# A change to a kernel

A Trainium2 kernel in Tile. Each change is traced through the code before it is run; then its result is given, and at the end why.

## The inputs

From the reference program:

~~~python
kernel_name = 'mk_adj_preln_d1_adj_768_0c56ca'
def setup_inputs(seed: int = 0):
    np.random.seed(seed)
    _w = jnp.asarray
    def _rec_inputs():
        import jax
        import jax.numpy as jnp
        _gk = jax.random.key(seed)
        x = -0.0001538 + 1 * jax.random.normal(jax.random.fold_in(_gk, 1), (128, 128, 768), jnp.float32)
        _a = jax.random.bernoulli(jax.random.fold_in(_gk, 2), 0.125, (128, 128, 128))
        _af = _a.astype(jnp.float32)
        _af = _af * jax.random.uniform(jax.random.fold_in(_gk, 3), (128, 128, 128), jnp.float32, 0.05, 0.999992)
        adj = _af
        return x, adj
    x, adj = _rec_inputs()
    def _L0_gnn_setup():
        import jax, jax.numpy as jnp
        import numpy as np
        B, N, D, H = (8, 1024, 768, 12)
        HD = D // H
        def _split_heads(x):
            b, n, _ = x.shape
            return x.reshape(b, n, H, HD).transpose(0, 2, 1, 3)
        key = jax.random.key(seed)
        ks = jax.random.split(key, 10)
        input_graph = jax.random.normal(ks[0], (B, N, D), dtype=jnp.float32)
        u = jax.random.uniform(ks[1], (B, N, N), dtype=jnp.float32)
        keep = jax.random.uniform(ks[2], (B, N, N)) < 0.15
        adj = jnp.where(keep, u, 0.0)
        s = 1.0 / np.sqrt(D)
        Wq = jax.random.normal(ks[3], (D, D), dtype=jnp.float32) * s
        bq = jnp.zeros((D,), dtype=jnp.float32)
        Wk = jax.random.normal(ks[4], (D, D), dtype=jnp.float32) * s
        bk = jnp.zeros((D,), dtype=jnp.float32)
        Wv = jax.random.normal(ks[5], (D, D), dtype=jnp.float32) * s
        bv = jnp.zeros((D,), dtype=jnp.float32)
        beta = jnp.asarray(0.1, dtype=jnp.float32)
        return {'input_graph': input_graph, 'adj': adj, 'Wq': Wq, 'bq': bq, 'Wk': Wk, 'bk': bk, 'Wv': Wv, 'bv': bv, 'beta': beta}
    _L0_gnn_all = _L0_gnn_setup()
    _L0_gnn_in = {k: v for k, v in _L0_gnn_all.items() if k in ('Wq', 'bq', 'Wk', 'bk', 'Wv', 'bv', 'beta', )}
    del _L0_gnn_all
    return {
        "x": x,
        "adj": adj,
        "L0_gnn_Wq": _L0_gnn_in["Wq"],
        "L0_gnn_bq": _L0_gnn_in["bq"],
        "L0_gnn_Wk": _L0_gnn_in["Wk"],
        "L0_gnn_bk": _L0_gnn_in["bk"],
        "L0_gnn_Wv": _L0_gnn_in["Wv"],
        "L0_gnn_bv": _L0_gnn_in["bv"],
        "L0_gnn_beta": _L0_gnn_in["beta"],
    }
~~~

## The kernel

This version passes the check below. Parts that the changes do not touch are left out, as marked.

~~~python
import math
from collections import deque
from contextlib import ExitStack
import concourse.bass as bass
import concourse.tile as tile
from concourse import mybir
from concourse.masks import make_identity
from concourse._compat import with_exitstack
F32 = mybir.dt.float32
I32 = mybir.dt.int32
U8 = mybir.dt.uint8
AF = mybir.ActivationFunctionType
ALU = mybir.AluOpType
AX = mybir.AxisListType
P = 128
HEADS = 12
GRP = 4
EPS = 1e-5
MASKED = -9000000000000000.0
SCORE_CAP = 60.0
BIAS_CAP = 20.0
SUM_CAP = 1e15
TINY = 1e-30
# ... lines 24 to 37 left out
):
    nc = tc.nc
    keep = ctx.enter_context(tc.tile_pool(name="keep", bufs=1))
    bad = keep.tile([1, 1], I32, name="bad")
# ... lines 42 to 46 left out
PRODUCTS = (
# ... lines 48 to 63 left out
SUMS_A = (
# ... lines 65 to 68 left out
SUMS_B = (
# ... lines 70 to 76 left out
PREPARED = (
# ... lines 78 to 82 left out
SC_AT = 1
WARM = 13
ZORDER = (1, 0, 3, 5, 2, 7, 10, 6, 11, 13, 4, 9, 14, 8, 12)
QORDER = (4, 0, 1, 8, 2, 3, 5, 6, 7, 10, 9, 11, 13, 12, 14)
LORDER = (1, 4, 0, 8, 5, 2, 10, 3, 6, 7, 13, 9, 11, 12, 14)
ORDER = {"qk0": ZORDER, "v": ZORDER, "qk1": QORDER}
RING = 5
RESIDENT = (3, 8, 12, 16, 20, 25, 29, 33, 35, 38, 41)
SPOT = ("S7", "S0", "S5", "S14", "S11", "S6", "S1", "S9", "S10", "S2")
LAG = {("v", 8): 4, ("v", 12): 4, ("qk1", 11): 4}
ZONES = (5, 1, 2, 3, 4, 0, 6)
LEFT = (6, 2, 1, 4, 3, 5, 0)
RIGHT = (3, 4, 2, 0, 1, 5, 6)
@with_exitstack
def direct(ctx, tc, x, adj, wq, bq, wk, bk, wv, bv, beta, out, bad):
    nc = tc.nc
    B, N, D = x.shape
    HD = D // HEADS
    NC = D // P
    NG = B // GRP
    W = GRP * N
    H2 = W // 2
    VH = D // 2
    VE = HD + 1
    ISCALE = math.sqrt(HD)
    SQ = 32
    NB = P // SQ
    QD = D // NB
    assert N == P and 2 * HD == P and B % GRP == 0 and W == 512 and NC == 6 and GRP == 4
    const = ctx.enter_context(tc.tile_pool(name="const", bufs=1))
    work = ctx.enter_context(tc.tile_pool(name="work", bufs=4))
    stat = ctx.enter_context(tc.tile_pool(name="stat", bufs=4))
    dram = ctx.enter_context(tc.tile_pool(name="dram", bufs=1, space=bass.MemoryType.DRAM))
    psum = ctx.enter_context(tc.tile_pool(name="psum", bufs=1, space=bass.MemoryType.PSUM))
    pairs = deque(psum.tile([P, 2, W], F32, name=f"pair{i}") for i in range(4))
    take, give = pairs.popleft, pairs.append
    xg, xp, A, full, wide, biasT, vt, qk = {}, {}, {}, {}, {}, {}, {}, {}
    RAW = NC * 6 * P
    sbig = const.tile([P, 2 * RAW + 2 * D + 2 * P], F32, name="sbig")
    def flat(lo, hi):
        return sbig[:, lo:hi]
    def block(i):
        return flat(7 * P * i, 7 * P * (i + 1)).rearrange("p (z n) -> p z n", n=P)
    spare = 7 * P * (len(SPOT) + 1)
    row_home = flat(spare, spare + D)
    def home_x(G, r):
        if (G, r) in ((0, 0), (1, 1)):
            t = flat(2 * RAW, 2 * RAW + 2 * D).rearrange("p (m f) -> p m f", f=QD)
        else:
            t = work.tile([P, 2 * NB, QD], F32, tag="x", name=f"x_{G}_{r}", bufs=1)
        xp[G, r] = t
        for g in range(2):
            xg[G, 2 * r + g] = t[:, g * NB:(g + 1) * NB, :]
        return t
    def load_x(G, r):
        home_x(G, r)
        src = x[G * GRP + 2 * r:G * GRP + 2 * r + 2].rearrange("g (b i) (a f) -> a i (g b) f", i=SQ, a=NB)
        for a in range(NB):
            nc.sync.dma_start(xp[G, r][a * SQ:(a + 1) * SQ], src[a])
    home_x(0, 0)
    for g in range(2):
        t = xg[0, g]
        for h, engine in enumerate((nc.sync, nc.scalar)):
            rows = slice(h * HD, (h + 1) * HD)
# ... lines 147 to 151 left out
    nhalf = const.tile([P, 1], F32, name="nhalf")
    nc.gpsimd.memset(nhalf, -0.5)
    ones = const.tile([P, P], F32, name="ones")
    nc.gpsimd.memset(ones, 1.0)
    tiny = const.tile([P, 1], F32, name="tiny")
    nc.gpsimd.memset(tiny, TINY)
    beta_s = const.tile([P, 1], F32, name="beta_s")
    NS = 2 * NG + 1
    seen = const.tile([P, NS], F32, name="seen")
    over = const.tile([P, NS + 24], F32, name="over")
    nc.gpsimd.memset(seen, 0.0)
    vring = [const.tile([P, 2 * GRP, VE], F32, name=f"v{i}") for i in range(6)]
# ... lines 164 to 166 left out
    for name, w in (("q", wq), ("k", wk), ("v", wv)):
        rows_of[name] = w.rearrange("(a c j) n -> a j c n", a=NB, j=SQ)
    def load_cols(engine, t, name, at, chunks=slice(0, NC)):
        for a in range(NB):
            engine.dma_start(t[a * SQ:(a + 1) * SQ], rows_of[name][a][:, chunks, at:at + t.shape[-1]])
    def name_raw(u, v):
        for k in range(3):
            for j in range(3):
                wt[f"qk{u}", f"B{k}{j}"] = v[:, 2 * k:2 * k + 2, :, j]
    def raw_qk(u, t, parts, engines=(nc.sync, nc.sync)):
        v = t.rearrange("p (c i j n) -> p c i j n", c=NC, i=2, j=3)
        for lo, hi in parts:
            for i, name in enumerate(("q", "k")):
                load_cols(engines[i], v[:, :, i, lo:hi].rearrange("p c j n -> p c (j n)"), name, (lo + 3 * u) * P)
        name_raw(u, v)
    def raw_qk1_piece(at):
        v = flat(0, RAW).rearrange("p (c i n) -> p c i n", c=NC, i=2)
        a, i = at // 2, at % 2
        nc.sync.dma_start(v[a * SQ:(a + 1) * SQ, :, i], rows_of[("q", "k")[i]][a][:, :, 3 * P:6 * P])
        if not at:
            name_raw(1, flat(0, RAW).rearrange("p (c i j n) -> p c i j n", c=NC, i=2, j=3))
    def raw_v():
        t = flat(RAW, RAW + NC * 4 * P).rearrange("p (c n) -> p c n", c=NC)
        own = flat(RAW + NC * 4 * P, 2 * RAW).rearrange("p (c n) -> p c n", c=NC)
        load_cols(nc.sync, t, "v", 0)
        load_cols(nc.sync, own, "v", 4 * P)
        for k in range(3):
            for j in range(3):
                b = t[:, :, j * 2 * P:(j + 1) * 2 * P] if j < 2 else own
                wt["v", f"B{k}{j}"] = b[:, 2 * k:2 * k + 2].rearrange("p c (i n) -> p c i n", i=2)
    sequence = [(sl, n) for sl in ("qk0", "v", "qk1") for n in ORDER[sl]]
    resident = {key: const.tile([P, 7, P], F32, name=f"res_{key[0]}_{key[1]}") for key in (sequence[at] for at in RESIDENT)}
    kept, tz = {}, {}
    made_in = [0]
    def quarters(t):
        return t[:, 0:6].rearrange("p (c z) n -> p c z n", c=2)[:, :, 0:2]
    def prepare(sl):
        def home(name):
            n = [i for i, p in enumerate(PRODUCTS) if p[1] == name][0]
            if (sl, n) in resident:
                return resident[sl, n]
            made_in[0] += sl != "qk1"
            if sl != "qk1" and made_in[0] % 8 in (2, 5, 7):
                t = work.tile([P, 2, W], F32, tag="e", name=f"prep_{sl}_{n}", bufs=3)
                return t.rearrange("p i w -> p (i w)")[:, 0:7 * P].rearrange("p (z n) -> p z n", n=P)
            return work.tile([P, 7, P], F32, tag="T", name=f"prep_{sl}_{n}", bufs=RING)
        def rest(n, t, b11, b12, b22, b=None):
            nc.vector.tensor_tensor(t[:, 6], b12, b11, ALU.subtract)
            nc.vector.tensor_tensor(t[:, 2], b22, b12, ALU.add)
            if b is not None:
                nc.gpsimd.tensor_copy(t[:, 0:2], b[:, 0])
                nc.gpsimd.tensor_copy(t[:, 3], b[:, 1, 0])
            nc.gpsimd.tensor_tensor(t[:, 4], t[:, 1], t[:, 6], ALU.add)
            nc.gpsimd.tensor_tensor(t[:, 5], t[:, 0], t[:, 4], ALU.subtract)
            if (sl, n) not in resident:
                k = kept[sl, n] = dram.tile([P, 7, P], F32, name=f"kept_{sl}_{n}")
                nc.sync.dma_start(k, t)
        made = {}
        def sums(name):
            for out, a, b, sign in SUMS_B:
                if out == name:
                    if out not in made:
                        made[out] = home(out)
                    at = [quarters(made[q]) if q in made else wt[sl, q] for q in (a.strip("-"), b)]
                    op = ALU.add if sign > 0 else ALU.subtract
                    if a[0] == "-":
                        nc.vector.scalar_tensor_tensor(quarters(made[out]), at[0], -1.0, at[1], op0=ALU.mult, op1=op)
                    else:
                        nc.vector.tensor_tensor(quarters(made[out]), at[0], at[1], op)
        def finish(name):
            n = [i for i, p in enumerate(PRODUCTS) if p[1] == name][0]
            if name in made:
                t = made[name]
                rest(n, t, t[:, 3], t[:, 4], t[:, 1])
            else:
                t, b = home(name), wt[sl, name]
                rest(n, t, b[:, 1, 0], b[:, 1, 1], b[:, 0, 1], b)
        steps = []
        for first, then_finish in PREPARED:
            for name in first:
                steps.append(lambda name=name: sums(name))
            for name in then_finish:
                steps.append(lambda name=name: finish(name))
        return steps
    def order_of(G, sl):
        return LORDER if G == NG - 1 and sl == "qk1" else ORDER[sl]
# ... lines 253 to 255 left out
    def load_T():
        if nt[0] < len(ring):
            G, sl, n = ring[nt[0]]
            nt[0] += 1
            t = tz[G, sl, n] = work.tile([P, 7, P], F32, tag="T", name=f"T_{G}_{sl}_{n}", bufs=RING)
            nc.sync.dma_start(t, kept[sl, n])
# ... lines 262 to 265 left out
    tables = const.tile([P, 1], F32, name="tables")
    loaded = nc.scalar.activation(tables, nhalf, AF.Relu)
    beta_c = const.tile([P, 1], F32, name="beta_c")
    nc.scalar.dma_start(beta_c, beta[None, :].to_broadcast([P, 1]))
    bqk = const.tile([P, 3, NC], F32, name="bqk")
    bqk_rows = work.tile([2 * NC, P], F32, tag="xo", name="bqk_rows", bufs=3)
    nc.scalar.dma_start(bqk_rows[0:NC], bq.rearrange("(c p) -> c p", p=P))
    nc.scalar.dma_start(bqk_rows[NC:2 * NC], bk.rearrange("(c p) -> c p", p=P))
    bv_b = const.tile([P, D], F32, name="bv_b")
    st, pm, rstd, shift = {}, {}, {}, {}
    def stats(G, g):
        if G not in st:
            st[G] = work.tile([P, GRP * NB, nc.vector.BN_STATS_DIM], F32, tag="xo", name=f"st_{G}", bufs=3)
        for b in range(NB):
            nc.vector.bn_stats(st[G][:, g * NB + b, :], xg[G, g][:, b, :])
    def halves(G, lo, hi, n):
        return st[G].rearrange("p b (h m) -> p b h m", h=2)[:, lo:hi, :, n]
    def moments_1(G, lo, hi):
        n = hi - lo
        bank = pm[G, lo, "bank"] = take()
        pm[G, lo] = bank[:, 0, 0:4 * n].rearrange("p (s b h) -> p s b h", s=2, h=2)
        for q in range(0, P, HD):
            nc.tensor.matmul(pm[G, lo][q:q + HD, 0], mean8.rearrange("p a i -> p (a i)")[:, q:q + HD],
                             halves(G, lo, hi, 1), start=True, stop=True)
        mean = stat.tile([P, n], F32, tag="mean", name=f"mean_{G}_{lo}", bufs=1)
        nc.vector.tensor_reduce(mean, pm[G, lo][:, 0], AX.X, ALU.add)
        d = stat.tile([P, n, 2], F32, tag="dev", name=f"dev_{G}_{lo}", bufs=1)
        nc.vector.tensor_tensor(d, halves(G, lo, hi, 1), mean[:, :, None].to_broadcast([P, n, 2]), ALU.add)
        nc.vector.tensor_tensor(d, d, d, ALU.mult)
        nc.vector.scalar_tensor_tensor(d, halves(G, lo, hi, 2), 2.0 / QD, d, op0=ALU.mult, op1=ALU.add)
        return mean, d
    def moments_2(G, lo, hi, mean, d):
        n = hi - lo
        for q in range(0, P, HD):
            nc.tensor.matmul(pm[G, lo][q:q + HD, 1], mean8.rearrange("p a i -> p (a i)")[:, q:q + HD], d,
                             start=True, stop=True)
        ve = stat.tile([P, n], F32, tag="ve", name=f"ve_{G}_{lo}", bufs=1)
        nc.vector.tensor_reduce(ve, pm[G, lo][:, 1], AX.X, ALU.add)
        give(pm[G, lo, "bank"])
        nc.vector.tensor_scalar(ve, ve, -1.0, EPS, op0=ALU.mult, op1=ALU.add)
        r = stat.tile([P, n], F32, tag="rstd", name=f"rstd_{G}_{lo}", bufs=1)
        nc.gpsimd.tensor_tensor(r, ve, nhalf.to_broadcast([P, n]), ALU.pow)
        t = stat.tile([P, n], F32, tag="shift", name=f"shift_{G}_{lo}", bufs=1)
        shifted = nc.gpsimd.tensor_tensor(t, mean, r, ALU.mult)
        for b in range(lo, hi):
            rstd[G, b], shift[G, b] = r[:, b - lo:b - lo + 1], t[:, b - lo:b - lo + 1]
        return shifted
    rows = {}
    def row_at(G, g):
        if G > 2:
            return row_home
        name = ("A01", "A02", "A00")[g % 3]
        home_A(1, name)
        return wide[1, name].rearrange("p z n -> p (z n)")[:, 0:D]
    def load_row(G, g):
        nc.sync.dma_start(row_at(G, g), x[G * GRP + g])
    def row_stats(G, g):
        if g == 0:
            rows[G] = stat.tile([P, 3, GRP], F32, tag="strow", name=f"strow_{G}", bufs=1)
        s = rows[G]
        row = row_at(G, g)
        nc.scalar.activation(row, row, AF.Copy, accum_out=s[:, 0, g:g + 1])
        nc.scalar.mul(s[:, 1, g:g + 1], s[:, 0, g:g + 1], -1.0 / D)
        nc.scalar.activation(row, row, AF.Square, bias=s[:, 1, g:g + 1], accum_out=s[:, 2, g:g + 1])
    def row_moments(G, first=5, then=8):
        ve = stat.tile([P, GRP], F32, tag="verow", name=f"verow_{G}", bufs=1)
        nc.vector.tensor_scalar(ve, rows[G][:, 2], 1.0 / D, EPS, op0=ALU.mult, op1=ALU.add)
        mean = rows[G][:, 1]
        t = stat.tile([P, 2, GRP], F32, tag="row2", name=f"row2_{G}", bufs=1)
        def powers():
            nc.gpsimd.tensor_tensor(t[:, 0], ve, nhalf.to_broadcast([P, GRP]), ALU.pow)
            nc.gpsimd.tensor_tensor(t[:, 1], mean, t[:, 0], ALU.mult)
        later(powers, 2)
        to = stat.tile([P, NB, 2, GRP], F32, tag="block2", name=f"block2_{G}", bufs=1)
        turned = dram.tile([SQ, NB, 2 * GRP], F32, name=f"turned_{G}")
        later(lambda: nc.sync.dma_start(turned.rearrange("i b s -> b i s"), t.rearrange("p s g -> p (s g)")), first)
        later(lambda: nc.sync.dma_start(to.rearrange("p b s g -> p (b s g)"),
                                        turned.rearrange("i b s -> i (b s)")[None].to_broadcast([NB, SQ, NB * 2 * GRP])), then)
        for g in range(GRP):
            for b in range(NB):
                rstd[G, g * NB + b], shift[G, g * NB + b] = to[:, b, 0, g:g + 1], to[:, b, 1, g:g + 1]
    def norm(G, g, lo=0, hi=NB):
        for b in range(lo, hi):
            t = xg[G, g][:, b, :]
            n = g * NB + b
            nc.scalar.activation(t, t, AF.Relu, bias=shift[G, n], scale=rstd[G, n])
    def home_A(G, name):
        if (G, name) in wide:
            return A[G, name]
        t = wide[G, name] = work.tile([P, 2 * GRP, P], F32, tag=name, name=f"{name}_{G}", bufs=1 + (name[1] == "0"))
        full[G, name] = t[:, 0:7]
        A[G, name] = t[:, GRP:2 * GRP].rearrange("p (c g) n -> p c (g n)", c=2)
        return A[G, name]
    def to_hT(G, r, k):
        t = home_A(G, f"A{r}{k}")
        src = xp[G, r].rearrange("p m (c j) -> p c m j", c=NC)[:, 2 * k:2 * k + 2]
        return nc.vector.transpose(t.rearrange("p c (m i) -> p c m i", i=SQ), src)
    def sum_acts(G, name):
        _, a, b, sign = [row for row in SUMS_A if row[0] == name][0]
        t = full[G, name] = block(SPOT.index(name))
        nc.vector.tensor_tensor(t, full[G, a], full[G, b], ALU.add if sign > 0 else ALU.subtract)
    def inner(G, name):
        t = wide[G, name]
        e = nc.gpsimd
        e.tensor_tensor(t[:, 0:2], t[:, 7:8].to_broadcast([P, 2, P]), t[:, 5:7], ALU.subtract)
        e.tensor_tensor(t[:, 2], t[:, 6], t[:, 0], ALU.subtract)
        e.tensor_tensor(t[:, 3], t[:, 4], t[:, 2], ALU.subtract)
    def load_adj(G):
        t = work.tile([P, GRP, NB, SQ], F32, tag="adj", name=f"adj_{G}", bufs=1)
        src = adj[G * GRP:(G + 1) * GRP].rearrange("g (b i) (a j) -> a i (g b) j", i=SQ, a=NB)
        for a in range(NB):
            nc.sync.dma_start(t[a * SQ:(a + 1) * SQ].rearrange("p g b j -> p (g b) j"), src[a])
        return t
    turned = {}
    def bias_steps(G):
        raw = turned.pop((G, "raw")).rearrange("p g b j -> p g (b j)")
        t = biasT[G] = work.tile([P, GRP, N], F32, tag="biasT", name=f"biasT_{G}", bufs=2)
        nc.vector.transpose(t, raw)
        trailing.append(lambda: nc.scalar.activation(raw, raw, AF.Square, scale=beta_s, accum_out=seen[:, NG + G:NG + G + 1]))
        yield
        nc.vector.tensor_scalar(raw, t, 0.0, MASKED, op0=ALU.is_le, op1=ALU.mult)
        yield
        nc.vector.scalar_tensor_tensor(t, t, beta_c, raw, op0=ALU.mult, op1=ALU.add)
    banks = {}
    between, deferred, weighing, trailing = deque(), deque(), deque(), deque()
    def later(f, slots=1):
        while len(deferred) < slots:
            deferred.append([])
        deferred[slots - 1].append(f)
    def overdue():
        if deferred:
            for f in deferred.popleft():
                f()
    def turn():
        while between and next(between[0], None) is None:
            between.popleft()
    homes = deque(const.tile([P, 7, P], F32, name=f"home{i}") for i in range(7))
    home_of = {}
    def home_qk(G, sl, r, j, zones=False):
        t = home_of[G, sl, r, j] = homes.popleft()
        return t if zones else t[:, 0:4].rearrange("p (i g) n -> p i (g n)", i=2)
    def leave(*key):
        homes.append(home_of.pop(key))
    def side(G, u, r, j, i, g):
        t = qk[G, f"qk{u}", r, j]
        if t.shape[1] == 2:
            return t[:, i, g * N:(g + 1) * N]
        return t[:, (3, 4, 0, 6)[2 * g + i], :]
    left = {}
    def product_z(G, sl, n):
# ... lines 416 to 424 left out
        for at, z in enumerate(ZONES):
# ... lines 426 to 435 left out
        for (r, j), sign in uses:
# ... lines 437 to 455 left out
            if not left[key]:
                last = order_of(G, sl) is LORDER
                engine = nc.vector if sl == "qk1" and (n == 13 or last and n in (11, 12, 14)) else nc.gpsimd
                later(lambda r=r, j=j, engine=engine: decode(G, sl, r, j, engine), 1 if last else LAG.get((sl, n), 1))
        if n == mine[-1]:
            give(banks.pop(chain))
        yield
    def decode(G, sl, r, j, e=nc.gpsimd):
        t = qk[G, sl, r, j]
        def twice(z):
            return t[:, z:z + 1].to_broadcast([P, 2, P])
# ... lines 467 to 474 left out
        def heads(z):
            return t[:, z].rearrange("p (h d) -> p h d", d=HD)
# ... lines 477 to 484 left out
    es, xo = {}, {}
    def load_xo(G, oc):
        t = xo[G, oc] = work.tile([P, GRP, P], F32, tag="xo", name=f"xo_{G}_{oc}", bufs=3)
        nc.sync.dma_start(t, x[G * GRP:(G + 1) * GRP, :, oc * P:(oc + 1) * P].rearrange("g n d -> n g d"))
    masking = deque()
    def scores(G, u, j):
# ... lines 491 to 493 left out
            keys, queries = (side(G, u, g // 2, j, i, g % 2) for i in (1, 0))
            for i in range(2):
                r = slice(i * HD, (i + 1) * HD)
                for k in range(0, N, HD):
                    nc.tensor.matmul(ps[k:k + HD, i, g * N:(g + 1) * N], keys[r, k:k + HD], queries[r],
                                     start=True, stop=True)
        for r in range(2):
            leave(G, f"qk{u}", r, j)
        def mask():
            e = es[G, oc] = work.tile([P, 2, W], F32, tag="e", name=f"e_{G}_{oc}", bufs=3)
            bias = biasT[G].rearrange("p g n -> p (g n)")[:, None].to_broadcast([P, 2, W])
            nc.vector.scalar_tensor_tensor(e, ps, SCORE_CAP * ISCALE, bias, op0=ALU.min, op1=ALU.add)
            give(ps)
            trailing.append(lambda: nc.scalar.activation(e, e, AF.Exp, scale=1.0 / ISCALE))
        masking.append(mask)
    sums, weighed = {}, {}
    def row_sums(G, oc):
        if G not in sums:
            sums[G] = stat.tile([P, 6, 2, 2, 4], F32, tag="sm", name=f"sm_{G}", bufs=1)
            weighed[G] = 0
        return sums[G][:, oc]
    def weigh(G, oc, pa, o, summed=False):
        n = pa.shape[1]
        t = row_sums(G, oc)
        if not summed:
            nc.vector.tensor_scalar(t[:, 0, 0:n], pa[:, :, :, HD], TINY, None, op0=ALU.max)
        nc.vector.reciprocal(t[:, 1, 0:n], t[:, 0, 0:n])
        weighed[G] += 1
        if weighed[G] == 6:
            last = G == NG - 1
            if last:
                nc.vector.tensor_reduce(seen[:, 2 * NG:2 * NG + 1], sums[G][:, 3:6, :, 0], AX.XYZ, ALU.max)
            nc.vector.tensor_reduce(seen[:, G:G + 1], sums[G][:, 0:3 if last else 6].rearrange(
                "p o i r b -> p (o i r b)"), AX.X, ALU.max)
        def divide():
            for r in range(n):
                for b in range(4):
                    nc.scalar.activation(o[:, r, b, 0:HD], pa[:, r, b, 0:HD], AF.Copy, scale=t[:, 1, r, b:b + 1])
        return divide
    def attend(G, oc, behind=4):
        between.append(attend_steps(G, oc, behind))
    def attend_steps(G, oc, behind):
        pair = take()
        e = es[G, oc]
        for r in range(2):
            pa = pair[:, r, 0:4 * VE].rearrange("p (b e) -> p b e", e=VE)
            for g in range(2):
                for i in range(2):
                    h = 2 * oc + i
                    k = e[:, i].rearrange("p (g n) -> p g n", g=GRP)[:, 2 * r + g]
                    for q in range(0, P, HD):
                        nc.tensor.matmul(pa[q:q + HD, 2 * g + i, :], k[:, q:q + HD],
                                         vt[G, "v", r, h // 4][:, 4 * g + h % 4, :], start=True, stop=True,
                                         skip_group_check=True)
                    if 0 < 4 * r + 2 * g + i < 7:
                        yield True
        o = e.rearrange("p i w -> p (i w)")[:, 0:8 * VE].rearrange("p (r b e) -> p r b e", r=2, e=VE)
        t = xo[G, oc]
        def leave_pair():
            nc.scalar.activation(row_sums(G, oc)[:, 0], pair[:, :, 0:4 * VE].rearrange("p r (b e) -> p r b e", e=VE)[:, :, :, HD],
                                 AF.Identity, bias=tiny)
            nc.scalar.copy(o.rearrange("p r b e -> p r (b e)"), pair[:, :, 0:4 * VE])
            give(pair)
            later(weighed_later, 2)
        def weighed_later():
            divide = weigh(G, oc, o, o, True)
            if behind > 5:
                later(lambda: trailing.append(divide), behind - 5)
            else:
                trailing.append(divide)
        weighing.append(leave_pair)
        def add():
            nc.vector.tensor_tensor(t, t.rearrange("p g (i d) -> p g i d", i=2),
                                    o[:, :, :, 0:HD].rearrange("p r (g i) d -> p (r g) i d", i=2), ALU.add)
        def send():
            nc.sync.dma_start(out[G * GRP:(G + 1) * GRP, :, oc * P:(oc + 1) * P].rearrange("g n d -> n g d"), t)
        ends = G == NG - 1
        later(add, behind)
        later(send, behind + (1 if ends else 2))
        yield True
    def scores_half(G, oc, r):
        u, j = oc // 3, oc % 3
        g0 = G * GRP + 2 * r
        if (oc, r) == (4, 1):
            t = work.tile([P, 2 * GRP, P], F32, tag="A12", name=f"xo_{G}_{oc}_{r}", bufs=1)[:, 0:2]
        else:
            t = work.tile([P, 2, P], F32, tag="xo", name=f"xo_{G}_{oc}_{r}", bufs=3)
        xo[G, oc, r] = t
        nc.sync.dma_start(t, x[g0:g0 + 2, :, oc * P:(oc + 1) * P].rearrange("g n d -> n g d"))
        ps = take()
        for g in range(2):
            keys, queries = (side(G, u, r, j, i, g) for i in (1, 0))
            for i in range(2):
                h = slice(i * HD, (i + 1) * HD)
                for k in range(0, N, HD):
                    nc.tensor.matmul(ps[k:k + HD, i, g * N:(g + 1) * N], keys[h, k:k + HD], queries[h],
                                     start=True, stop=True)
        e = es[G, oc, r] = work.tile([P, 2, 2, N], F32, tag="e", name=f"e_{G}_{oc}_{r}", bufs=3)
        bias = biasT[G][:, 2 * r:2 * r + 2, :].rearrange("p g n -> p (g n)")[:, None].to_broadcast([P, 2, H2])
        e2 = e.rearrange("p i g n -> p i (g n)")
        nc.vector.scalar_tensor_tensor(e2, ps[:, :, 0:H2], SCORE_CAP * ISCALE, bias, op0=ALU.min, op1=ALU.add)
        give(ps)
        nc.scalar.activation(e2, e2, AF.Exp, scale=1.0 / ISCALE)
    def attend_half(G, oc, r, late, now=True):
        if "o" not in left:
            left["o"] = work.tile([P, 2 * NB, QD], F32, tag="x", name="o_last", bufs=1).rearrange("p m f -> p (m f)")
            left["at"] = 0
        o = left["o"][:, left["at"]:left["at"] + 2 * P].rearrange("p (b d) -> p b d", d=HD)
        left["at"] += 2 * P
        bank = take()
        pa = bank[:, 0, 0:4 * VE].rearrange("p (b e) -> p b e", e=VE)
        for i in range(2):
            for g in range(2):
                h = 2 * oc + i
                for q in range(0, P, HD):
                    nc.tensor.matmul(pa[q:q + HD, 2 * g + i, :], es[G, oc, r][:, i, g, q:q + HD],
                                     vt[G, "v", r, h // 4][:, 4 * g + h % 4, :], start=True, stop=True)
        t = xo[G, oc, r]
        g0 = G * GRP + 2 * r
        def send():
            nc.sync.dma_start(out[g0:g0 + 2, :, oc * P:(oc + 1) * P].rearrange("g n d -> n g d"), t)
        def scale():
            if not late:
                weigh(G, oc, pa[:, None], o[:, None])()
                give(bank)
                return
            m = left[oc, r] = stat.tile([P, 2, 4], F32, tag="smhalf", name=f"sm_{G}_{oc}_{r}", bufs=3)
            nc.vector.tensor_scalar(m[:, 0], pa[:, :, HD], TINY, None, op0=ALU.max)
            nc.vector.reciprocal(m[:, 1], m[:, 0])
            for b in range(2):
                nc.scalar.activation(o[:, b], pa[:, b, 0:HD], AF.Copy, scale=m[:, 1, b:b + 1])
        def sum_up():
            if late:
                m, at = left.pop((oc, r)), NS + 8 * (oc - 3)
                nc.vector.tensor_scalar(over[:, at:at + 4], pa[:, :, HD], SUM_CAP, None, op0=ALU.is_ge)
                nc.vector.tensor_scalar(over[:, at + 4:at + 8], pa[:, :, HD], 1.0 / SUM_CAP, None, op0=ALU.is_le)
                for b in range(2, 4):
                    to = t[:, b // 2, (b % 2) * HD:(b % 2 + 1) * HD]
                    nc.vector.scalar_tensor_tensor(to, pa[:, b, 0:HD], m[:, 1, b:b + 1], to, op0=ALU.mult, op1=ALU.add)
                give(bank)
                nc.vector.tensor_add(t[:, 0], t[:, 0], o[:, 0:2].rearrange("p j d -> p (j d)"))
# ... lines 635 to 637 left out
        if now:
            later(lambda: (scale(), sum_up()))
        return scale, sum_up
    def trail():
        while trailing:
            trailing.popleft()()
    def behind_product(at, todo):
        pending = [masking.popleft() for _ in range(len(masking))]
        for f in pending:
            f()
        for f in todo.get(at, ()):
            f()
        while weighing:
            weighing.popleft()()
        overdue()
    def run(products, todo):
        for at, steps in enumerate(products):
            next(steps)
            behind_product(at, todo)
            next(steps)
            trail()
            for f in todo.get((at, "post"), ()):
                f()
    def slice_z(G, sl, todo):
        run([product_z(G, sl, n) for n in order_of(G, sl)], todo)
    def plain_slice(G, sl, todo, rows=(0, 1)):
        n = 0
        row0 = None
        for r in rows:
            for j in range(3):
# ... lines 668 to 671 left out
                for at, k in [(at, k) for at in parts for k in range(3)]:
                    a, b = A[G, f"A{r}{k}"], wt[sl, f"B{k}{j}"]
                    for i in range(2):
                        for c in range(2):
# ... lines 676 to 678 left out
                            for q in range(0, P, HD) if sl == "qk1" else (slice(0, P),):
                                q = slice(q, q + HD) if sl == "qk1" else q
                                with ExitStack() as behind:
                                    if sl == "qk0" and r == 1:
                                        behind.enter_context(tc.issue_after(row0.ins))
                                    last = nc.tensor.matmul(p[q, i, at], lhs[:, q], rhs, start=(k == 0 and c == 0),
                                                            stop=(c == 1), skip_group_check=True)
# ... lines 686 to 715 left out
    first = {}
    def rows_1(g, h):
        t = xg[0, g].rearrange("p b f -> p (b f)")
        if not h:
            first["st", g] = stat.tile([P, 2, nc.vector.BN_STATS_DIM], F32, tag="strow_0", name=f"strow0_{g}", bufs=2)
        s = first["st", g]
        with ExitStack() as behind:
            if g:
                behind.enter_context(tc.issue_after(first[("ve", "dve")[h]].ins))
            nc.vector.bn_stats(s[:, h, :], t[:, h * VH:(h + 1) * VH])
        if not h:
            return None
        mv = stat.tile([P, nc.vector.BN_AGGR_DIM], F32, tag="mvrow_0", name=f"mvrow0_{g}", bufs=2)
        nc.vector.bn_aggr(mv, s)
        ve = stat.tile([P, 1], F32, tag="verow_0", name=f"verow0_{g}", bufs=2)
        first["ve"] = nc.vector.tensor_scalar(ve, mv[:, 1:2], EPS, None, op0=ALU.add)
        r = stat.tile([P, 1], F32, tag="rsrow", name=f"rsrow_{g}", bufs=2)
        nc.gpsimd.tensor_tensor(r, ve, nhalf, ALU.pow)
        return mv, r
    def rows_2(g, mv, r):
        v = xg[0, g].rearrange("p b (c j) -> p c b j", c=NC)
        for k in range(3):
            if not k:
                first["rows", g] = work.tile([P, 3, 2, P], F32, tag="e", name=f"rows_{g}", bufs=3)
            n = first["rows", g][:, k]
            first["dve"] = nc.vector.tensor_scalar(n.rearrange("p c (b j) -> p c b j", b=NB), v[:, 2 * k:2 * k + 2], mv[:, 0:1], r, op0=ALU.subtract,
                                                   op1=ALU.mult)
            bank = take()
            p = bank[:, 0, 0:H2].rearrange("p (c i) -> p c i", c=2)
            for c in range(2):
                nc.tensor.transpose(p[:, c, :], n[:, c, :], ident)
            if not g:
                home_A(0, f"A0{k}")
            t = A[0, f"A0{k}"][:, :, g * N:(g + 1) * N]
            nc.scalar.activation(t, p, AF.Relu)
            give(bank)
    warm = take()
    for n in range(WARM):
        nc.tensor.matmul(warm[:, 0, 0:P], ident, ident, start=True, stop=True)
    give(warm)
    got = [rows_1(0, h) for h in range(2)]
    rows_1(1, 0)
    rows_2(0, *got[1])
    got = rows_1(1, 1)
    def second():
        rows_2(1, *got)
        bank = take()
        nc.tensor.transpose(bank[:, 0, 0:2 * NC], bqk_rows, ident[0:2 * NC, 0:2 * NC])
        nc.scalar.copy(bqk[:, 0:2].rearrange("p i c -> p (i c)"), bank[:, 0, 0:2 * NC])
        give(bank)
        nc.gpsimd.tensor_tensor(bqk[:, 2], bqk[:, 1], bqk[:, 0], ALU.subtract)
        nc.gpsimd.tensor_scalar(beta_s, beta_c, 1.0005 * math.sqrt(SUM_CAP) / BIAS_CAP, None, op0=ALU.mult)
        nc.gpsimd.tensor_scalar(beta_c, beta_c, ISCALE, None, op0=ALU.mult)
        fold = work.tile([P, SQ], F32, tag="xo", name="fold", bufs=3)
        with tc.issue_after(first["dve"].ins):
            nc.vector.tensor_reduce(fold, ident.rearrange("p (a i) -> p i a", i=SQ), AX.X, ALU.add)
        nc.vector.tensor_scalar(mean8, fold[:, None, :].to_broadcast([P, NB, SQ]), -0.125, None, op0=ALU.mult)
        for v in vring:
            nc.gpsimd.memset(v[:, :, HD:VE], 1.0)
    def half(step):
        if step == 0:
            for g in range(2, GRP):
                stats(0, g)
        elif step == 1:
            first["got"] = moments_1(0, 2 * NB, 4 * NB)
        else:
            first["pool"] = moments_2(0, 2 * NB, 4 * NB, *first["got"])
            for g in range(2, GRP):
                norm(0, g)
            for k in range(3):
                first["dve"] = to_hT(0, 1, k)
    def behind_rows(f, *args):
        with tc.issue_after(first["dve"].ins):
            return f(*args)
    def after(f, *args):
        with tc.issue_after(first["dve"].ins), tc.issue_after(first["pool"].ins):
            return f(*args)
    def halve_bias():
        b = bv_b.rearrange("p (j i n) -> p j i n", j=3, i=2)
        nc.gpsimd.tensor_tensor(b[:, :, 1], b[:, :, 1], b[:, :, 0], ALU.subtract)
    def add_raw(G):
        turned[G, "raw"] = load_adj(G)
    todo, steps, mom = {}, {}, []
    def then(at, f, *args):
        todo.setdefault(at, []).append(lambda: f(*args))
    def bias(G, *at):
        def go():
            if G not in steps:
                steps[G] = bias_steps(G)
            next(steps[G], None)
        for n in at:
            then(n, go)
    def attention(G, u, at, behind=5):
        for n, j in at:
            then(n - 3, load_xo, G, 3 * u + j)
            then((n, "post"), attend, G, 3 * u + j, behind)
    def at_slots(f, G, slots):
        for at, names in slots:
            for name in names:
                then(at, f, G, *((int(name[1]), int(name[2])) if f is to_hT else (name,)))
    def turn_act(G, slots, behind=0):
        for at, name in slots:
            then(at, to_hT, G, int(name[1]), int(name[2]))
            if behind is not None:
                then(at + behind, inner, G, name)
    def sums_at(G, slots):
        for at, name in slots:
            then(at, sum_acts, G, name)
    prep = deque(prepare("qk0") + prepare("v"))
    def step(count):
        for _ in range(count):
            if prep:
                prep.popleft()()
    then(0, behind_rows, half, 0)
    then(3, half, 1)
    then(4, half, 2)
    for r in range(2):
        then(5, load_x, 1, r)
    for n in range(5, 18):
        then(n, after, step, 2)
    plain_slice(0, "qk0", todo)
    ordered = ctx.enter_context(ExitStack())
    ordered.enter_context(tc.manual_schedule())
    todo.clear()
    for g in range(GRP):
        then(g, stats, 1, g)
        then(13 + g, norm, 1, g)
    for n in range(8):
        then(5 + n, raw_qk1_piece, n)
    then(5, lambda: prep.extend(prepare("qk1")))
    then(9, lambda: mom.extend(moments_1(1, 0, GRP * NB)))
    then(12, lambda: moments_2(1, 0, GRP * NB, *mom))
    for n in range(18):
        then(n, step, 2 - (n < 4))
    bias(0, 8, 10, 13)
    for g, at in enumerate((0, 1, 2, 6)):
        then((at, "post"), load_row, 2, g)
    for g, at in enumerate((5, 7, 9, 12)):
        then((at, "post"), row_stats, 2, g)
    then((14, "post"), add_raw, 1)
    plain_slice(0, "v", todo)
    todo.clear()
    for n, j in ((1, 0), (4, 1), (7, 2)):
        then((n, "post"), scores, 0, 0, j)
    attention(0, 0, ((10, 0), (12, 1), (14, 2)), 8)
    turn_act(1, ((4, "A01"), (5, "A02"), (6, "A00"), (9, "A10"), (10, "A11"), (11, "A12")))
    for n in range(18):
        then(n, step, 2 - (n > 8))
    then(1, halve_bias)
    sums_at(1, ((12, "S1"), (13, "S9"), (14, "S10"), (15, "S2")))
    then(0, row_moments, 2)
    then((7, "post"), load_x, 2, 0)
    then((14, "post"), load_row, 3, 0)
    then(12, homes.append, block(len(SPOT)))
    bias(1, 4, 6, 8)
    for n in range(RING):
        then(10 + n, load_T)
    plain_slice(0, "qk1", todo, (1, 0))
    for G in range(1, NG):
        more = G + 1 < NG
        todo.clear()
        then(3, scores, G - 1, 1, 2)
        then(5, scores, G - 1, 1, 0)
        then((6, "post"), scores, G - 1, 1, 1)
        attention(G - 1, 1, ((7, 2), (10, 0), (12, 1)))
        sums_at(G, ((0, "S7"), (1, "S0"), (4, "S5"), (7, "S14"), (9, "S11")))
        if G == 1:
            todo[0].insert(0, lambda: sum_acts(1, "S6"))
        if more:
            for g in range(2):
                for h in range(2):
                    then((2 * g + h, "post"), norm, G + 1, g, 2 * h, 2 * h + 2)
            turn_act(G + 1, ((8, "A01"), (9, "A00"), (11, "A02")), None)
            then((12, "post"), load_x, G + 1, 1)
            if G + 2 < NG:
                then((7, "post"), row_stats, G + 2, 0)
                then((9, "post"), load_row, G + 2, 1)
        slice_z(G, "qk0", todo)
        todo.clear()
        then(0, scores, G, 0, 2)
        then(2, scores, G, 0, 1)
        then(7, scores, G, 0, 0)
        if more:
            then((11, "post"), add_raw, G + 1)
            for n, at in enumerate((3, 4, 7, 8)):
                then((at, "post"), norm, G + 1, 2 + n // 2, n % 2 * 2, n % 2 * 2 + 2)
            turn_act(G + 1, ((10, "A11"),), 1)
            for at, name in ((4, "A01"), (5, "A00"), (6, "A02")):
                then(at, inner, G + 1, name)
            if G + 2 < NG:
                for g, at in ((1, 1), (2, 5), (3, 10)):
                    then((at, "post"), row_stats, G + 2, g)
                    if g < 3:
                        then((at + 1, "post"), load_row, G + 2, g + 1)
        slice_z(G, "v", todo)
        todo.clear()
        if not more:
            break
        attention(G, 0, ((3, 2), (9, 1)))
        attention(G, 0, ((12, 0),), 6)
        turn_act(G + 1, ((1, "A10"), (4, "A12")), 1)
        sums_at(G + 1, ((6, "S1"), (7, "S9"), (8, "S2"), (11, "S6"), (13, "S10")))
        bias(G + 1, 0, 2, 4)
        if G + 2 < NG:
            then(5, row_moments, G + 2, 6, 9)
            then((6, "post"), load_x, G + 2, 0)
        if G + 3 < NG:
            then((10, "post"), load_row, G + 3, 0)
        slice_z(G, "qk1", todo)
    for at, f, *args in (
        (0, load_xo, 0), (0, load_xo, 1), (0, load_xo, 2), (2, attend, 2), (5, attend, 0), (8, attend, 1),
        (9, scores_half, 3, 1), (10, scores_half, 5, 0), (11, attend_half, 3, 1, False), (12, attend_half, 5, 0, False),
# ... lines 928 to 936 left out
    for part in ending.pop():
        part()
    ending.append(attend_half(G, 4, 0, False, False))
    ending[-1][0]()
    nc.vector.tensor_scalar(over[:, 0:NS], seen, SUM_CAP, None, op0=ALU.is_ge)
    for oc, r in ((3, 0), (4, 1)):
        ending.append(attend_half(G, oc, r, True, False))
        ending[-1][0]()
    for _, part in ending:
        part()
    pf = take()
    nc.tensor.matmul(pf[0:1, 0, 0:NS + 24], ones[:, 0:1], over, start=True, stop=True)
    nc.vector.tensor_reduce(bad, pf[0:1, 0, 0:NS + 24], AX.X, ALU.max)
    ordered.close()
@with_exitstack
def general(ctx, tc, x, adj, wq, bq, wk, bk, wv, bv, beta, out):
    nc = tc.nc
    B, N, D = x.shape
    HD = D // HEADS
    NC = D // P
    VH = D // 2
    SCALE = 1.0 / math.sqrt(HD)
    const = ctx.enter_context(tc.tile_pool(name="gconst", bufs=1))
    work = ctx.enter_context(tc.tile_pool(name="gwork", bufs=2))
    psum = ctx.enter_context(tc.tile_pool(name="gpsum", bufs=1, space=bass.MemoryType.PSUM))
    ident = const.tile([P, P], F32, name="g_ident")
    make_identity(nc, ident)
    nhalf = const.tile([P, 1], F32, name="g_nhalf")
    nc.gpsimd.memset(nhalf, -0.5)
    beta_c = const.tile([P, 1], F32, name="g_beta")
    nc.sync.dma_start(beta_c, beta[None, :].to_broadcast([P, 1]))
    with tc.For_i(0, D, P) as at:
        cols = bass.ds(at, P)
        w_sb = {}
        for name, src in (("wq", wq), ("wk", wk), ("wv", wv)):
            w_sb[name] = work.tile([P, NC, P], F32, tag=name, name=f"g_{name}", bufs=1)
            nc.sync.dma_start(w_sb[name], src[:, cols].rearrange("(c p) d -> p c d", p=P))
        bq_c = work.tile([P, 1], F32, tag="bq", name="g_bq", bufs=1)
        bk_c = work.tile([P, 1], F32, tag="bk", name="g_bk", bufs=1)
        bv_b = work.tile([P, P], F32, tag="bv", name="g_bv", bufs=1)
# ... lines 977 to 979 left out
        with tc.For_i(0, B, 1) as b:
            one = bass.ds(b, 1)
            xg = work.tile([P, D], F32, tag="x", name="g_x")
            nc.sync.dma_start(xg, x[one].rearrange("b n d -> (b n) d"))
            a = work.tile([P, N], F32, tag="a", name="g_a")
            nc.sync.dma_start(a, adj[one].rearrange("b q k -> (b q) k"))
            o = work.tile([P, P], F32, tag="o", name="g_o")
            nc.sync.dma_start(o, x[one, :, cols].rearrange("b n d -> (b n) d"))
            bias = work.tile([P, N], F32, tag="bias", name="g_bias")
            nc.vector.tensor_scalar(bias, a, beta_c, None, op0=ALU.mult)
            kp = work.tile([P, N], U8, tag="kp", name="g_kp")
            nc.vector.tensor_scalar(kp, a, 0.0, None, op0=ALU.is_gt)
            st = work.tile([P, 2, nc.vector.BN_STATS_DIM], F32, tag="st", name="g_st")
            for s in range(2):
                nc.vector.bn_stats(st[:, s, :], xg[:, s * VH:(s + 1) * VH])
            mv = work.tile([P, nc.vector.BN_AGGR_DIM], F32, tag="mv", name="g_mv")
            nc.vector.bn_aggr(mv, st)
            ve = work.tile([P, 1], F32, tag="ve", name="g_ve")
            nc.vector.tensor_scalar(ve, mv[:, 1:2], EPS, None, op0=ALU.add)
            rstd = work.tile([P, 1], F32, tag="rstd", name="g_rstd")
            nc.gpsimd.tensor_tensor(rstd, ve, nhalf, ALU.pow)
            xn = work.tile([P, D], F32, tag="xn", name="g_xn")
            nc.vector.tensor_scalar(xn, xg, mv[:, 0:1], rstd, op0=ALU.subtract, op1=ALU.mult)
            hT = work.tile([P, NC, N], F32, tag="hT", name="g_hT")
            for c in range(NC):
                pt = psum.tile([P, N], F32, tag="pt", name=f"g_pt{c}")
                nc.tensor.transpose(pt, xn[:, c * P:(c + 1) * P], ident)
                nc.scalar.activation(hT[:, c, :], pt, AF.Relu)
            pv = psum.tile([P, P], F32, tag="pv", name="g_pv")
            pq = psum.tile([P, N], F32, tag="pq", name="g_pq")
            pk = psum.tile([P, N], F32, tag="pk", name="g_pk")
# ... lines 1011 to 1015 left out
            v = work.tile([P, P], F32, tag="v", name="g_v")
            nc.vector.tensor_add(v, pv, bv_b)
            qT = work.tile([P, N], F32, tag="q", name="g_q")
            kT = work.tile([P, N], F32, tag="k", name="g_k")
            nc.vector.tensor_scalar(qT, pq, bq_c, SCALE, op0=ALU.add, op1=ALU.mult)
            nc.scalar.activation(kT, pk, AF.Identity, bias=bk_c)
            for j in range(2):
                r = slice(j * HD, (j + 1) * HD)
                sc = psum.tile([P, N], F32, tag="sc", name=f"g_sc{j}")
                nc.tensor.matmul(sc, qT[r, :], kT[r, :], start=True, stop=True)
                t = work.tile([P, N], F32, tag="t", name=f"g_t{j}")
# ... lines 1027 to 1029 left out
                nmax = work.tile([P, 1], F32, tag="nmax", name=f"g_nmax{j}")
                nc.vector.tensor_reduce(nmax, t, AX.X, ALU.max, negate=True)
                sm = work.tile([P, 1], F32, tag="sm", name=f"g_sm{j}")
                nc.scalar.activation(t, t, AF.Exp, bias=nmax, accum_out=sm)
                rs = work.tile([P, 1], F32, tag="rs", name=f"g_rs{j}")
                nc.vector.reciprocal(rs, sm)
                pp = psum.tile([P, N], F32, tag="pp", name=f"g_pp{j}")
                nc.tensor.transpose(pp, t, ident)
                pT = work.tile([P, N], F32, tag="pT", name=f"g_pT{j}")
                nc.scalar.copy(pT, pp)
                pa = psum.tile([P, HD], F32, tag="pa", name=f"g_pa{j}")
                nc.tensor.matmul(pa, pT, v[:, r], start=True, stop=True)
                nc.vector.scalar_tensor_tensor(o[:, r], pa, rs, o[:, r], op0=ALU.mult, op1=ALU.add)
            nc.sync.dma_start(out[one, :, cols].rearrange("b n d -> (b n) d"), o)
_INS = ['x', 'adj', 'L0_gnn_Wq', 'L0_gnn_bq', 'L0_gnn_Wk', 'L0_gnn_bk', 'L0_gnn_Wv', 'L0_gnn_bv', 'L0_gnn_beta']
_OUTS = [((128, 128, 768), 'float32')]
def kernel(**inputs):
# ... lines 1047 to 1053 left out
    for name in _INS:
# ... lines 1055 to 1057 left out
        args.append(nc.dram_tensor(f"in_{name}_dram", a.shape, _mybir.dt.from_np(a.dtype), kind="ExternalInput").ap())
    for i, (shape, dtype) in enumerate(_OUTS):
        dt = _mybir.dt.from_np(_np.dtype(dtype))
        args.append(nc.dram_tensor(f"out_{i}_dram", shape, dt, kind="ExternalOutput").ap())
# ... lines 1062 to 1067 left out
~~~

## The check

Each version is built for the chip and then run in the instruction-level simulator with its race detector on. The run must end, and the outputs must be finite and agree with the reference within bounds. A version can fail by a data race, a semaphore race, a deadlock, NaN or inf, wrong values, a read of memory that it has not written, or a refusal by the build. The simulator fills memory that was never written with NaN and refuses most reads of bytes that still belong to an earlier tile. Tile gives a tile its slot at its first write; tiles of one tag take their slots in the order in which the code first writes them, while other ready work may be reordered; a deadlock over slots is found when the kernel is built. The race detector takes semaphore waits and drains, with what follows from them, as order. Queue order serves between TensorE's matmuls and transposes, except in the row-tile case below; on another engine it does not order a compute instruction's write after an earlier compute instruction's read, whatever the distance. It also counts as data races, when nothing orders them, two engines on one PSUM bank and 32-partition quadrant, reads included; two matmuls from different row tiles of one tiling mode into one bank and quadrant; and two Pool instructions in which different Q7 cores both read or both write the same 16 partitions, the cores being counted from each operand's start partition. A wait on an engine's compute instruction covers its earlier compute instructions. Most reads of SBUF or PSUM bytes last written under another tensor's name are refused, padding included.

## Change 1, to the kernel above

~~~diff
--- before.py
+++ after.py
@@ -344,6 +344,13 @@
         for g in range(GRP):
             for b in range(NB):
                 rstd[G, g * NB + b], shift[G, g * NB + b] = to[:, b, 0, g:g + 1], to[:, b, 1, g:g + 1]
+    def norm_dve(G, g):
+        for b in range(NB):
+            t = xg[G, g][:, b, :]
+            n = g * NB + b
+            nc.vector.tensor_scalar(t, t, rstd[G, n], shift[G, n], op0=ALU.mult, op1=ALU.add)
+        t = xg[G, g]
+        nc.vector.tensor_scalar(t, t, 0.0, None, op0=ALU.max)
     def norm(G, g, lo=0, hi=NB):
         for b in range(lo, hi):
             t = xg[G, g][:, b, :]
@@ -780,8 +787,8 @@
             first["got"] = moments_1(0, 2 * NB, 4 * NB)
         else:
             first["pool"] = moments_2(0, 2 * NB, 4 * NB, *first["got"])
-            for g in range(2, GRP):
-                norm(0, g)
+            norm_dve(0, 2)
+            norm(0, 3)
             for k in range(3):
                 first["dve"] = to_hT(0, 1, k)
     def behind_rows(f, *args):
@@ -857,7 +864,8 @@
     todo.clear()
     for n, j in ((1, 0), (4, 1), (7, 2)):
         then((n, "post"), scores, 0, 0, j)
-    attention(0, 0, ((10, 0), (12, 1), (14, 2)), 8)
+    for n, j, behind in ((10, 0, 10), (12, 1, 8), (14, 2, 8)):
+        attention(0, 0, ((n, j),), behind)
     turn_act(1, ((4, "A01"), (5, "A02"), (6, "A00"), (9, "A10"), (10, "A11"), (11, "A12")))
     for n in range(18):
         then(n, step, 2 - (n > 8))
~~~

### Trace

1. The hunks, in order.
 - Hunk 1 adds `norm_dve(G, g)`: five `nc.vector.tensor_scalar` calls, in place on `xg[G, g]` ([128, 4, 192] F32, tag "x"), with the scalars `rstd[G, n]` and `shift[G, n]`.
 - Hunk 2, in `half` step 2, replaces the loop `for g in range(2, GRP): norm(0, g)` with `norm_dve(0, 2)` and `norm(0, 3)`.
 - Hunk 3 changes the `behind` argument of the attention of group 0, oc 0, from 8 to 10. Oc 1 and oc 2 stay at 8. This moves `divide`, `add` and `send`, which hold tiles of the tags "e" and "xo".

2. Hunk 1, operands. Every operand is SBUF F32 and starts at partition 0. The two scalars are [P, 1] slices of `r` and `t` in `moments_2`, both F32; the Trainium skill page "VectorE: DVE Perf Modes" asks that two [P, 1] scalars share a dtype, and these do. Input and output are the same bytes with the same pattern, so no half overlaps another half's source. `nc.vector.tensor_scalar(t, t, 0.0, None, op0=ALU.max)` has the same form as `nc.vector.tensor_scalar(ve, mv[:, 1:2], EPS, None, op0=ALU.add)`. The operands are legal.

3. Hunk 1, arithmetic. Does the sign of `shift` fit `mult` then `add`? `mean8` is built with the factor `-0.125`, so `mean` in `moments_1` is negative, and `shift = mean * r` is -mean·rstd. The old path was Relu(x·rstd + shift). The new path gives max(x·rstd + shift, 0) in two passes. For g = 2, n runs 8, 9, 10, 11; `moments_2(0, 2 * NB, 4 * NB, ...)` fills `rstd[0, 8..15]` just before. The values agree.

4. Hunk 2, order. `plain_slice(0, "qk0", todo)` runs before `tc.manual_schedule()` is entered, and Tile tracks these dependencies. The writers of `r` and `t` are Pool instructions and the readers are now Vector ones, which is a tracked RAW. The max reads what the four earlier Vector writes left, also tracked. `to_hT(0, 1, k)` follows on Vector and reads `xp[0, 1]`, written by Vector (g = 2) and by ScalarE (g = 3). `first["dve"]` is still the last transpose and `first["pool"]` is still the `shifted` instruction. No new tile and no slot appear. A cycle would need a Pool instruction placed after `first["dve"]` that `norm_dve` reads from; `r` and `t` are made outside `after`, so there is none.

5. Hunk 3, what `behind` moves. In `attend_steps`, `later(add, behind)` and `later(send, behind + (1 if ends else 2))` are registered when the last matmuls are traced. `later(f, k)` puts f in `deferred[k - 1]`, and each `overdue()` pops one list. So f runs at the k-th `overdue()` from then on, a pop in the same product being number 1. For oc 0 that gives add at 10 and send at 12, where they were 8 and 10.

6. When does attend of oc 0 finish? It is queued at `(10, "post")` and the generator yields seven times, so its earliest end is in product 11. `turn` is called in lines left out, and the body of `plain_slice` that calls `overdue()` is left out too. The keys `range(18)` in this slice indicate 18 products, and `run` shows one `behind_product` per product. With one `overdue()` per product and that earliest end, products 11 to 17 give counts 1 to 7. In the `qk0` slice of G = 1, products 0, 1, 2, 3 and 4 give counts 8, 9, 10, 11 and 12. So add runs in product 2 and send in product 4 at the earliest. Before the change they ran in products 0 and 2 at the earliest. A slower pace of turns would only push both later.

7. Tag "e" (bufs=3). `o` is a view of `e`, and the last reader of e_0_0 is `add`. The next new "e" tile is e_0_5: `then(3, scores, G - 1, 1, 2)` queues its mask, and `behind_product(4)` runs it. Add of oc 0 runs before that, in product 2 at the earliest. For oc 1 the end is in product 13 at the earliest: then counts 1 to 5 are in products 13 to 17, and the eighth in product 2; its slot is needed by the mask in product 6. For oc 2 the end is in product 15 at the earliest, and add then comes in product 4; its slot is needed in product 7. The divide of oc 0 is also later: `weighed_later` runs at count 2, then `later(..., 5)` is registered inside an `overdue()` whose list was already popped, so it reaches `trailing` at count 7, still before the add at count 10. No "e" slot is asked for too early.

8. Tag "xo" (bufs=3). `load_xo(0, 0..2)` at products 7, 9 and 11 fills three slots; the earlier users of the tag, `st_1` among them, were read by the end of the v slice. The next new "xo" tile comes from `attention(G - 1, 1, ((7, 2), (10, 0), (12, 1)))` with G = 1: `then(n - 3, load_xo, ...)` gives load_xo(0, 5) at product 4, load_xo(0, 3) at 7 and load_xo(0, 4) at 9.

9. Is a slot free at product 4? The sends, at the earliest: oc 0 in product 4 (step 6); oc 1 at count 10 from product 13, which is product 4; oc 2 at count 10 from product 15, which is product 6. So the order inside product 4 decides. `behind_product` runs `for f in todo.get(at, ()): f()` before `overdue()`, which comes last. load_xo(0, 5) is therefore written before both sends. With the old value, the send of oc 0 ran before product 4 and its slot was free.

10. What follows? `load_xo` makes the tile's first write by `nc.sync.dma_start(t, x[...])`, and that write needs a slot. All three are held by xo_0_0, xo_0_1 and xo_0_2. The earliest release needs `nc.sync.dma_start(out[...], t)` of oc 0 or 1, which is later in the code and on the same sync queue. Under `tc.manual_schedule()`, which was entered before the v slice, the code's order is the order of issue, so the send cannot pass the load. The load waits for the send, and the send stands behind the load.

11. Could the count be off? One extra `overdue()` between product 11 and the end of `plain_slice` would move the send to product 3 and close the cycle. The printed lines show none, but lines 686 to 715 are left out. The other loads close: at product 7 the sends of oc 0 and oc 1 are past.

12. Forecast. Hunks 1 and 2 hold in values, operands and order. Hunk 3 lets load_xo(0, 5) ask for an "xo" slot just before the send that would free it, in a region whose order is fixed. That is a slot deadlock which the build should find. The remaining doubt is the number of `overdue()` calls in the unseen part of `plain_slice`.

Verdict before the run: it deadlocks (chance of passing: 17 in 100).

### Result

The version deadlocked.

~~~text
DeadlockException: Deadlock detected!
Tile xo_0_5_1402 (needed by I-1403, InstDMACopy from kernel.py::495) is waiting for a slot of tag 'xo' of pool 'work' (bufs=3); all of that tag's slots are held by xo_0_0_1020, xo_0_1_1080, xo_0_2_1127.
If the tiles on a line above must be live at the same time, raise bufs= for their tag or give some of them another tag.
  line 1070, in kernel: with _tile.TileContext(nc) as tc:
~~~

## Trying a fix

Steps 9 and 10 of the trace found this: xo_0_5_1402, loaded by I-1403 at line 495, needs one of the bufs=3 "xo" slots held by xo_0_0_1020, xo_0_1_1080 and xo_0_2_1127. `behind` 10 also put oc 0's send at count 12; only its add should move.

~~~diff
--- before.py
+++ after.py
@@ -577,5 +577,5 @@
         ends = G == NG - 1
         later(add, behind)
-        later(send, behind + (1 if ends else 2))
+        later(send, behind + (0 if behind > 9 else 1 if ends else 2))
         yield True
     def scores_half(G, oc, r):
~~~

Oc 0's add stays at count 10, and its send follows in the same list, the count at which the passing kernel sent it. The slot is then free before `load_xo(0, 5)`, as in the passing kernel, whose unseen turns are the same. The other printed `behind` values keep their sends. The later add still precedes the mask of product 4 that needs the "e" slot. A second fault hidden in hunks 1 or 2 is the remaining risk. Chance of passing: 87 in 100.

The patched version passed the check.

The run confirms that sending oc 0 at count 10 frees the slot in time; the patched version was not run on a chip. It cures the fault and keeps add at 10, but gives up the two counts between add and send: the send is written in the same list as the add it waits for, at the count that the passing kernel gave it. "only its add should move" is too narrow: `divide` moves too, from count 5 to 7. Registering `load_xo` at `(n - 3, "post")` is another, untried place, resting on the left-out pace of turns. No run tested `norm_dve` alone.

## Why change 1 failed

Tiles of one tag are first written in the code's order; that is a rule of Tile. `manual_schedule` then keeps the load ahead of a send written later, as the deadlock bears out. Inside one product, `behind_product` runs its `todo` entries before `overdue()`. Before the change, `behind` 8 put the send of oc 0 at count 10, product 2 by the trace's count, ahead of the load in product 4.

On a chip. The build stops while the instructions are being ordered, so no program exists and nothing reaches a chip.

The trace in hindsight. The forecast was right, and the trace reached the cause that the message reports. Steps 6, 8, 9 and 10 decided it.

Step 6 rested on left-out lines of `plain_slice` for where `turn` and `overdue()` are called, and step 11 said so. Step 10 assumed that `manual_schedule` keeps the code's order. The waiting tile and the three holders support both; the exact product in which the attend ends is not printed. Step 11 says that one extra `overdue()` would "close the cycle"; by the trace's count it would break it, because the send would then be written in product 3, ahead of the load.

The patched version keeps `norm_dve`, so what steps 2 to 4 conclude stands for this check. It also keeps the later `divide` and add of oc 0, and the pass bears out step 7 as far as those two go.

To carry over. When a delay in a hand-ordered schedule is lengthened, count to the product where the tile's last reader now runs, and compare it with the first write of the same tag that needs that tile's slot, given `bufs` and the other holders, including which of the two comes first inside one product.
